# A change to a kernel

A Trainium2 kernel in raw Bass. Each change is traced through the code before it is run; then its result is given, and at the end why.

## The inputs

From the reference program:

~~~python
kernel_name = 'mk_sandwich_d1_jaxref_r8_9686e9'
~~~

The reference program's inputs, by name, type and shape:

~~~text
L0_attn_x: float32 [16, 512, 128]
L0_attn_norm_w: float32 [128]
L0_attn_norm_b: float32 [128]
L0_attn_in_proj_w: float32 [128, 512]
L0_attn_conv_w: float32 [256, 4]
L0_attn_conv_b: float32 [256]
L0_attn_x_proj_w: float32 [256, 160]
L0_attn_dt_proj_w: float32 [128, 256]
L0_attn_dt_proj_b: float32 [256]
L0_attn_A_log: float32 [256, 16]
L0_attn_D_param: float32 [256]
L0_attn_out_proj_w: float32 [256, 128]
L0_ffn_router_weight: float32 [16, 128]
L0_ffn_router_bias: float32 [16]
L0_ffn_gate_proj_bias: float32 [16, 256]
L0_ffn_up_proj_bias: float32 [16, 256]
L0_ffn_down_proj_bias: float32 [16, 128]
L0_ffn_gate_proj_blocks: uint8 [16, 256, 64]
L0_ffn_gate_proj_scales: uint8 [16, 256, 4]
L0_ffn_up_proj_blocks: uint8 [16, 256, 64]
L0_ffn_up_proj_scales: uint8 [16, 256, 4]
L0_ffn_down_proj_blocks: uint8 [16, 128, 128]
L0_ffn_down_proj_scales: uint8 [16, 128, 8]
~~~

## The kernel

This version passes the check below. Parts that the changes do not touch are left out, as marked.

~~~python
import math
from contextlib import ExitStack
import concourse.bass as bass
from concourse import mybir
F32, BF16, I32, U32, U8 = (mybir.dt.float32, mybir.dt.bfloat16, mybir.dt.int32,
                           mybir.dt.uint32, mybir.dt.uint8)
F8 = mybir.dt.float8e4
ALU = mybir.AluOpType
ACT = mybir.ActivationFunctionType
AX = mybir.AxisListType
P = 128
NB, L, DM = 16, 512, 128
DI, NS, TAPS = 256, 16, 4
HALF = DI // P
JT = L // P
TOKENS = NB * L
NE, FI, TOPK = 16, 256, 4
# ... lines 18 to 24 left out
ID, WEIGHT = 3 * DM // 2, 3 * DM // 2 + 1
# ... lines 26 to 28 left out
def build(nc, x, norm_w, norm_b, in_w, conv_w, conv_b, xp_w, dt_w, dt_b, a_log, d_par, out_w,
# ... lines 30 to 35 left out
    with ExitStack() as ctx:
        def sb(name, shape, dt=F32):
            return ctx.enter_context(nc.sbuf_tensor(name, shape, dt))
        keep = dict(
            ident=sb("ident", [P, P]), identb=sb("identb", [P, P], BF16),
# ... lines 41 to 44 left out
            dtw=sb("dtw", [P, DI]), ow=sb("ow", [P, HALF, DM]), a_neg=sb("a_neg", [P, HALF, NS]),
            nw=sb("nw", [P, 1]), nbias=sb("nbias", [P, 1]), cb=sb("cb", [P, HALF]),
# ... lines 47 to 52 stand in the diff
            tab_e=sb("tab_e", [1, NT], I32), tab_r=sb("tab_r", [1, NT], I32),
            hs_wd=sb("hs_wd", [P, 4 * HALF * L]),
            cs_bd=sb("cs_bd", [P, 2 * GROUP * L]),
            bds=sb("bds", [96, NE * DM], BF16), bs3=sb("bs3", [P, 3, NE], BF16),
            base=sb("base", [P, NE]), ebase=sb("ebase", [P, NE]), iota_e=sb("iota_e", [P, NE]),
# ... lines 58 to 63 left out
def setup_phase(nc, keep, norm_w, norm_b, in_w, conv_w, conv_b, xp_w, dt_w, dt_b, a_log, d_par,
                out_w, rt_w, rt_b, d_bias):
    ident, identb = keep["ident"], keep["identb"]
    with ExitStack() as ctx:
        def sb(name, shape, dt=F32):
            return ctx.enter_context(nc.sbuf_tensor(name, shape, dt))
        def sem(name):
# ... lines 71 to 77 stand in the diff
        @block.sync
        def _(sp):
            def load(dst, src, slow=False):
                sp.dma_start(dst, src, allow_slow_non_contiguous=slow).then_inc(w_in, 16)
# ... lines 82 to 96 left out
            sp.wait_ge(w_in, NW * 16)
        @block.gpsimd
        def _(pool):
            nc.gpsimd.memset(ident[:], 0.0).then_inc(made, 1)
            pool.wait_ge(made, 1)
            nc.gpsimd.affine_select(out=ident[:], in_=ident[:], compare_op=ALU.not_equal,
                                    fill=1.0, base=0, pattern=[[-1, P]],
                                    channel_multiplier=1).then_inc(made, 1)
            pool.wait_ge(made, 2)
            nc.gpsimd.tensor_copy(identb[:], ident[:]).then_inc(made, 1)
            nc.gpsimd.iota(keep["iota_e"][:], [[1, NE]], base=0, channel_multiplier=0,
                           allow_small_or_imprecise_dtypes=True).then_inc(made, 1)
            pool.wait_ge(made, 4)
            nc.gpsimd.tensor_scalar(keep["ebase"][:], keep["iota_e"][:], float(REGION), None,
                                    ALU.mult).then_inc(made, 1)
            pool.wait_ge(made, 5)
            nc.gpsimd.tensor_copy(keep["base"][:], keep["ebase"][:]).then_inc(made, 1)
            sel, tri = keep["sel"], keep["tri"]
            nc.gpsimd.memset(sel[:], 0.0).then_inc(sel_made, 1)
            nc.gpsimd.memset(tri[:], 0.0).then_inc(sel_made, 1)
            nc.gpsimd.memset(keep["onesb"][:], 1.0)
            nc.gpsimd.memset(keep["bds"][:], 0.0)
# ... lines 119 to 125 stand in the diff
                nc.gpsimd.affine_select(out=sel[:], in_=sel[:], compare_op=ALU.not_equal,
                                        fill=1.0, base=-32 * part, pattern=[[-1, NS], [0, P]],
                                        channel_multiplier=1).then_inc(sel_made, 1)
            nc.gpsimd.affine_select(out=tri[:], in_=tri[:], compare_op=ALU.is_ge, fill=1.0,
                                    base=0, pattern=[[-1, P]], channel_multiplier=1)
            for part, at, size in ((0, 32, 32), (1, 32, 64), (1, 64, 32)):
                pool.wait_ge(sel_made, 6 + (part == 1 and at == 64))
                ins = nc.gpsimd.affine_select(
                    out=less[:, part, at:at + size], in_=less[:, part, at:at + size],
                    compare_op=ALU.not_equal, fill=-1.0, base=0, pattern=[[-1, size]],
# ... lines 136 to 141 stand in the diff
            nc.vector.tensor_reduce(ow_sum[:], keep["ow"][:], AX.X, ALU.add).then_inc(ow_done, 1)
            dve.wait_ge(ow_done, 1)
            nc.vector.tensor_scalar(ow_sum[:], ow_sum[:], 1.0 / DM, None, ALU.mult
# ... lines 145 to 156 left out
            dve.wait_ge(made, 3)
# ... lines 158 to 171 left out
            dve.wait_ge(a_exp, 1)
            nc.vector.tensor_scalar(keep["a_neg"][:], keep["a_neg"][:], -1.0, None, ALU.mult)
        @block.scalar
        def _(act):
            act.wait_ge(w_in, NW * 16)
            nc.scalar.activation(keep["a_neg"][:], keep["a_neg"][:], ACT.Exp).then_inc(a_exp, 1)
def mamba_phase(nc, keep, x, moe, b3_d, rows_d, x1_d, c_d):
    ident, identb = keep["ident"], keep["identb"]
    base, iota_e = keep["base"], keep["iota_e"]
# ... lines 181 to 183 left out
    with ExitStack() as ctx:
        def sb(name, shape, dt=F32):
            return ctx.enter_context(nc.sbuf_tensor(name, shape, dt))
        def bank(name):
            return ctx.enter_context(nc.psum_tensor(name, [P, 512], F32))
        def sem(name):
            return ctx.enter_context(nc.semaphore(name))
# ... lines 191 to 200 stand in the diff
        xs, sres = xsr[:, :, 0], xsr[:, :, 1]
        delta = sb("delta", [P, 2, HALF * L])
        du = sb("du", [P, 2, HALF, L])
# ... lines 204 to 210 stand in the diff
        hn = sb("hn", [P, JT, DM])
        hT = sb("hT", [P, L + TAPS - 1])
# ... lines 213 to 215 left out
        zt = sb("zt", [P, HALF * L])
# ... lines 217 to 219 left out
        hs = keep["hs_wd"][:].rearrange("p (r l) -> p r l", r=RING)
        hc = sb("hc", [P, RING, HALF * L])
# ... lines 222 to 246 stand in the diff
        free = dA[:].rearrange("p r l -> p (r l)")[0:1]
        spans = dict(cmp=NT * NE, ti=NT, ef=NT, valid=NT, rowf=NT, cnt=NE, cnti=NE, ntile=NE,
# ... lines 249 to 259 left out
        last_rows = {
            NB - 2: [spare[:, 0:WIDE], spare[:, WIDE:2 * WIDE],
                     du[:, 0].rearrange("p h l -> p (h l)").bitcast(BF16)[:, 0:WIDE]],
            NB - 1: [hc[:].rearrange("p r l -> p (r l)").bitcast(BF16)[:, k * WIDE:(k + 1) * WIDE]
# ... lines 264 to 269 stand in the diff
        codes_w = raw.bitcast(U32)[:, 0:1536]
        scl_w, scl8 = raw.bitcast(U32)[:, 1536:1632], raw.bitcast(U8)[:, 6144:6528]
        scl32 = raw.bitcast(I32)[:, 1632:2016]
        part = raw.bitcast(U32)[:, 2016:4064].rearrange("p (i c) -> p i c", i=4)
# ... lines 274 to 280 left out
        names = """loaded loaded_g loaded_u loaded_d link quant turned stored w_pool xa_in xb_in x1_ready x1_out
            pre var_ready r1_ready r12_ready m12_ready h_ready hT_ps hT_ready xs_ps xs_ready res_ps
# ... lines 283 to 297 stand in the diff
        def early(b, k):
            return isinstance(b, int) and b < k
        def late(b, k):
            return isinstance(b, int) and b >= NB - k
# ... lines 302 to 306 left out
        def _(sp):
            def load_x(b, dst, done):
                sp.dma_start(dst, x[bass.ds(b, 1)].rearrange("a (j p) c -> p (a j) c", p=P)
                             ).then_inc(S[done], 16)
            def store_x1(b):
                sp.wait_ge(S["x1_ready"], b + 1)
# ... lines 313 to 320 left out
                    sp.sem_inc(S["passed"], 1)
# ... lines 322 to 389 left out
        def _(act):
            def exp_ln_tables():
# ... lines 392 to 399 stand in the diff
                                     ).then_inc(S["r12_ready"], 1)
            def normal(dst, src, r, mr, done):
                for j in range(JT):
                    last = nc.scalar.activation(dst[:, j, :], src[:, j, :], ACT.Identity,
                                                scale=r[:, j:j + 1], bias=mr[:, j:j + 1])
                last.then_inc(done, 1)
# ... lines 406 to 410 left out
            def skip(b, p):
                act.wait_ge(S["xb_in"], b * 16 + 16)
                if not early(b, 1):
                    act.wait_ge(S["op_ps"], b)
                normal(xk, xb[:, p], rr1[:, p, 0], mr1[:, p, 0], S["skip_ready"])
# ... lines 416 to 422 stand in the diff
                nc.scalar.activation(hT[:, TAPS - 1:], pP[:], ACT.Identity, scale=nw[:],
                                     bias=nbias[:]).then_inc(S["hT_ready"], 1)
            def pre_xs(b, p, h):
# ... lines 426 to 428 left out
                nc.scalar.activation(lin[:, 0, h], pP[:], ACT.Identity,
                                     bias=cb[:, h:h + 1]).then_inc(S["xs_ready"], 1)
# ... lines 431 to 434 left out
            def pre_silu(b, p):
                act.wait_ge(S["xs_ready"], 2 * b + 2)
                act.wait_ge(S["sres_ready"], 2 * b + 2)
                if not early(b, 2):
                    act.wait_ge(S["y3_ready"], b - 1)
# ... lines 440 to 444 left out
            def pre_z(b, p, h):
# ... lines 446 to 448 left out
                nc.scalar.activation(zt[:, h * L:(h + 1) * L], pP[:], ACT.Identity,
                                     bias=dtb[:, h:h + 1]).then_inc(S["z_ready"], 1)
# ... lines 451 to 461 left out
            def pre_softplus(b, p):
                act.wait_ge(S["z_ready"], 2 * b + 2)
                nc.scalar.activation(az[:], zt[:], ACT.Abs).then_inc(S["pre_act"], 1)
# ... lines 465 to 472 left out
            def decay(b, p, n):
# ... lines 474 to 479 left out
                nc.scalar.activation(buf[:, 0:L], delta[:, p, 0:L], ACT.Exp,
# ... lines 481 to 492 stand in the diff
            def post_hi(b, p):
                act.wait_ge(S["xn_ready"], b + 1)
                if late(b, 1):
                    act.wait_ge(S["sc_done"], (NB - 2) * 256)
                elif not early(b, 1):
                    act.wait_ge(S["meta"], (b - 1) * META + 3)
# ... lines 499 to 514 stand in the diff
                act.wait_ge(S["turned"], c + 1)
                nc.scalar.activation(w_all[:, c * CW:(c + 1) * CW], wps[c % 2], ACT.Copy,
                                     scale=64.0).then_inc(S["stored"], 1)
            def pre(b, p, slot):
# ... lines 519 to 541 left out
                elif slot == 12:
                    pre_softplus_ln(b, p)
            def norm(b, p, slot):
                if slot == 9:
                    pre_r1(b, p)
# ... lines 547 to 564 stand in the diff
                    if ahead:
                        decay(*ahead)
                    if not early(b, 1):
                        post(b - 1, 1 - p, n)
# ... lines 569 to 609 left out
        def _(pool):
            def scaled_state(b, n):
# ... lines 612 to 618 left out
                nc.gpsimd.tensor_tensor(
                    hc[:, n % RING].rearrange("p (h l) -> p h l", h=HALF),
                    hs[:, n % RING].rearrange("p (h l) -> p h l", h=HALF),
                    cs[:, n % (2 * GROUP)].rearrange("p (o l) -> p o l", o=1).to_broadcast([P, HALF, L]),
                    ALU.mult).then_inc(S["hc_ready"], 1)
            def pre_shift(b, p):
# ... lines 625 to 631 stand in the diff
                nc.gpsimd.tensor_scalar(mr1[:, p], mr1[:, p], -1.0, None, ALU.mult
                                        ).then_inc(S["m12_ready"], 1)
# ... lines 634 to 640 stand in the diff
                nc.gpsimd.tensor_scalar(m3[:], m3[:], -1.0, None, ALU.mult
                                        ).then_inc(S["m3_ready"], 1)
            def scatter(b, p, k, j):
                words = rows[:].bitcast(U32)[:, p]
                if j == 0:
# ... lines 646 to 652 stand in the diff
                        pool.wait_ge(S["sc_done"], b * 256 + 64 * k)
# ... lines 654 to 661 stand in the diff
                        nc.gpsimd.tensor_scalar(idb[:], idb[:], TOPK * L, None, ALU.add
                                                ).then_inc(S["meta"], 1)
                c = j * TOPK + k
                nc.gpsimd.indirect_dma_start(
                    rows_d, bass.IndirectOffsetOnAxis(ap=slu[:, p, c:c + 1], axis=0),
                    words[:, j, :], None).then_inc(S["sc_done"], 16)
                if j == 0 and k == TOPK - 1:
                    pool.wait_ge(S["meta"], (b + 1) * META)
                    pool.sem_inc(S["passed"], 1)
# ... lines 671 to 677 stand in the diff
                    if k:
                        words = last_rows[b][k - 1].bitcast(U32).rearrange(
                            "p (j c) -> p j c", j=JT)
                    else:
# ... lines 682 to 689 stand in the diff
                        nc.gpsimd.indirect_dma_start(
                            rows_d, bass.IndirectOffsetOnAxis(ap=slu[:, p, c:c + 1], axis=0),
                            words[:, j, :], None).then_inc(S["sc_last"], 16)
                nc.gpsimd.tensor_scalar(idb[:], idb[:], TOPK * L, None, ALU.add
                                        ).then_inc(S["wide_done"], 1)
                pool.wait_ge(S["wide_done"], (b - NB + 3) * (2 * TOPK + 1))
            def batch(b, p):
                for n in range(NS):
                    scaled_state(b, n)
                    if n == 0 and late(b, 1):
# ... lines 700 to 702 left out
                        nc.gpsimd.iota(pad.bitcast(U32)[:, :, ID], [[0, 2]], base=NO_TOKEN,
                                       channel_multiplier=0).then_inc(S["pad_made"], 1)
# ... lines 705 to 731 left out
        def _(dve):
            def stats(src, sts, chain, at):
                for j in range(JT):
                    nc.vector.bn_stats(sts[:, j, :], src[:, j, :]).then_inc(chain, 1)
                dve.wait_ge(chain, at + JT)
                dve.sem_inc(S["passed"], 1)
            def aggregate(m, sts, done):
                for j in range(JT):
                    last = nc.vector.bn_aggr(m[:, j, :], sts[:, j, :])
                last.then_inc(done, 1)
            def pre_stats(b, p):
                dve.wait_ge(S["xa_in"], b * 16 + 16)
# ... lines 744 to 750 stand in the diff
                                               ).then_inc(S["delta_ready"], 1)
                dve.wait_ge(S["delta_ready"], b + 1)
                nc.vector.tensor_tensor(du[:, p].rearrange("p h l -> p (h l)"), delta[:, p],
                                        xs[:, p].rearrange("p h l -> p (h l)"), ALU.mult
                                        ).then_inc(S["du_ready"], 1)
            def drive(b, p, n):
# ... lines 757 to 762 left out
                nc.vector.tensor_tensor(
                    pD[:].rearrange("p (h l) -> p h l", h=HALF), du[:, p],
                    pB[n % 2][:].rearrange("p (o l) -> p o l", o=1).to_broadcast([P, HALF, L]),
                    ALU.mult).then_inc(S["dbu_ready"], 1)
            def scan(b, n):
# ... lines 768 to 772 left out
                nc.vector.tensor_tensor_scan(hs[:, n % RING], dA[:, n % RING], pD[:],
                                             0.0, ALU.mult, ALU.add).then_inc(S["h_done"], 1)
            def post_y(b, p):
                dve.wait_ge(S["hc_used"], (b + 1) * NS)
                if not early(b, 1):
# ... lines 778 to 787 stand in the diff
                    dve.wait_ge(S["x1_out"], b * 16)
                    dve.wait_ge(S["xn_ready"], b)
                for j in range(JT):
                    last = nc.vector.scalar_tensor_tensor(
# ... lines 792 to 811 stand in the diff
                dve.wait_ge(S["lg_ps"], b + 1)
                nc.vector.tensor_tensor(
                    lg[:], pQ[:, 0:JT * NE].rearrange("p (j e) -> p j e", e=NE),
                    rtb[:].rearrange("p (o e) -> p o e", o=1).to_broadcast([P, JT, NE]),
                    ALU.add).then_inc(S["lg_done"], 1)
                dve.wait_ge(S["lg_done"], b + 1)
                dve.sem_inc(S["passed"], 1)
                for j in range(JT):
                    last = nc.vector.max(top[:, j], lg[:, j])
                last.then_inc(S["top_ready"], 1)
                dve.wait_ge(S["top_ready"], b + 1)
                dve.sem_inc(S["passed"], 1)
                for j in range(JT):
# ... lines 825 to 855 stand in the diff
                    hp[:], hot[:],
# ... lines 857 to 875 stand in the diff
                steps = 0
                def step(ins):
                    ins.then_inc(S["link"], 1)
                for m in range(3):
                    dve.wait_ge(words[m], 16 * LOADS[m])
# ... lines 881 to 901 left out
                    for c in range(4 * m, 4 * m + 4):
# ... lines 903 to 906 left out
                        scale = scl32[:, c * 32:(c + 1) * 32].bitcast(F32).rearrange(
                            "p (b o) -> p b o", o=1).to_broadcast([P, 32, 16])
                        for t, src in enumerate((lo8, hi8)):
                            last = nc.vector.tensor_tensor(
                                pair[:, :, :, t],
                                src[:, c * CB:(c + 1) * CB].bitcast(F8).rearrange(
                                    "p (b k) -> p b k", k=16), scale, ALU.mult)
# ... lines 914 to 939 stand in the diff
                for n in range(NS):
# ... lines 941 to 950 left out
            nc.vector.tensor_scalar(keep["bu"][:], keep["bu"][:], 1.0, None, ALU.add)
            nc.vector.tensor_scalar(keep["bg"][:], keep["bg"][:], SIG_SCALE, None, ALU.mult)
            pre_stats(1, 1)
            pre_delta(0, 0)
            dve.wait_ge(S["stored"], CHUNKS)
# ... lines 956 to 969 stand in the diff
            nc.vector.tensor_copy(endi[:], keep["base"][0:1, :]).then_inc(S["end_ready"], 1)
# ... lines 971 to 1008 left out
        def _(pe):
            mm = nc.tensor.matmul
            def pre_hT(b, p):
# ... lines 1012 to 1017 stand in the diff
            def pre_in(b, p, h, taps):
# ... lines 1019 to 1081 left out
            def post_out(b):
# ... lines 1083 to 1092 left out
                last.then_inc(S["op_ps"], 1)
            def post_xnT(b):
                pe.wait_ge(S["xn_ready"], b + 1)
                if not late(b, 2):
                    pe.wait_ge(S["s_ready"], b + 3)
                for j in range(JT):
                    last = nc.tensor.transpose(pQ[:, j * P:(j + 1) * P], xn[:, j, :], ident[:])
                last.then_inc(S["xnT_ps"], 1)
            def post_logits(b):
                pe.wait_ge(S["xnT_ready"], b + 1)
                for j in range(JT):
# ... lines 1104 to 1109 stand in the diff
                for j in range(JT):
                    for i in range(j + 1):
                        mm(pQ[:, j * NE:(j + 1) * NE], (tri if i == j else onesb)[:],
# ... lines 1113 to 1140 left out
            def second_of(b, p, slot, pre, post):
                if pre and slot == 6:
                    pre_res(b + 1, 1 - p, 1)
                elif pre and slot == 8:
                    pre_dr(b + 1, 1 - p)
                elif pre and slot == 9:
                    pre_less(b + 1, 1 - p, 0, S["hi_ready"], S["mid_ps"])
# ... lines 1148 to 1155 stand in the diff
                    second = following(b, p, n, 2)
                    if second:
# ... lines 1158 to 1194 left out
def expert_phase(nc, keep, rows_d, yk_d, x1_d, out):
# ... lines 1196 to 1200 left out
    with ExitStack() as ctx:
        def sb(name, shape, dt=F32):
            return ctx.enter_context(nc.sbuf_tensor(name, shape, dt))
# ... lines 1204 to 1206 left out
        def sem(name):
            return ctx.enter_context(nc.semaphore(name))
# ... lines 1209 to 1233 left out
        def early(t, k):
            return isinstance(t, int) and t < k
        def late(t, k):
            return isinstance(t, int) and t >= NT - k
# ... lines 1238 to 1414 left out
        self.nc, self.keep, self.yk_d, self.x1_d, self.out = nc, keep, yk_d, x1_d, out
        self.sums, self.scattered, self.sums_free = sums, scattered, sums_free
        def sb(name, shape, dt=F32):
            return ctx.enter_context(nc.sbuf_tensor(name, shape, dt))
        def sem(name):
            return ctx.enter_context(nc.semaphore(name))
# ... lines 1421 to 1425 left out
        self.st, self.mv = sb("stc", [P, 2, JT, 6]), sb("mvc", [P, 2, JT, 2])
        self.lnv, self.rr = sb("lnvc", [P, 2, JT]), sb("rrc", [P, 2, JT])
# ... lines 1428 to 1442 left out
    def early(c, k):
        return isinstance(c, int) and c < k
# ... lines 1445 to 1467 left out
        nc, ident = self.nc, self.keep["ident"]
        for done, count in self.sums_free:
# ... lines 1470 to 1562 left out
~~~

## The check

Each version is built for the chip and then run in the instruction-level simulator with its race detector on. The run must end, and the outputs must be finite and agree with the reference within bounds. A version can fail by a data race, a semaphore race, a deadlock, NaN or inf, wrong values, a read of memory that it has not written, or a refusal by the build. The simulator fills memory that was never written with NaN and refuses most reads of bytes that still belong to an earlier tile.

## Change 1, to the kernel above

~~~diff
--- before.py
+++ after.py
@@ -47,6 +47,7 @@
             dtb=sb("dtb", [P, HALF]), dpar=sb("dpar", [P, HALF]), rtw=sb("rtw", [P, NE]),
             rtb=sb("rtb", [P, NE]), sel=sb("sel", [96, NS, P], BF16),
             tri=sb("tri", [P, P], BF16), onesb=sb("onesb", [P, P], BF16),
+            negb=sb("negb", [P, P], BF16),
             less=sb("less", [96, 2, 96], BF16), rep3=sb("rep3", [2 * NS, 3, 2 * NS]),
             eps2_col=sb("eps2_col", [P, 1]),
             eps_col=sb("eps_col", [P, 1]), one_col=sb("one_col", [P, 1]), dg=sb("dg", [P, HALF, P]),
@@ -71,7 +72,8 @@
             return ctx.enter_context(nc.semaphore(name))
         cw = sb("cw", [P, DI, TAPS])
         ow_sum, ow_done = sb("ow_sum", [P, HALF]), sem("ow_done")
-        made, w_in, a_exp, sel_made = (sem(n) for n in ("made", "w_in", "a_exp", "sel_made"))
+        made, w_in, a_exp, sel_made, neg_made = (
+            sem(n) for n in ("made", "w_in", "a_exp", "sel_made", "neg_made"))
         NW = 17
         bsp, bsr, bs_done = sb("bsp", [P, NE]), sb("bsr", [P, NE]), sem("bs_done")
         block = ctx.enter_context(nc.Block())
@@ -119,7 +121,8 @@
             nc.gpsimd.memset(keep["eps_col"][:], EPS)
             nc.gpsimd.memset(keep["one_col"][:], 1.0)
             nc.gpsimd.memset(keep["eps2_col"][:], EPS * EPS)
-            less = keep["less"]
+            less, negb = keep["less"], keep["negb"]
+            nc.gpsimd.memset(negb[:], 0.0).then_inc(neg_made, 1)
             nc.gpsimd.memset(less[:], 0.0).then_inc(sel_made, 1)
             for part in range(3):
                 pool.wait_ge(sel_made, 3 + part)
@@ -136,6 +139,9 @@
                     channel_multiplier=1)
                 if part == 1 and at == 32:
                     ins.then_inc(sel_made, 1)
+            pool.wait_ge(neg_made, 1)
+            nc.gpsimd.affine_select(out=negb[:], in_=negb[:], compare_op=ALU.not_equal, fill=-1.0,
+                                    base=0, pattern=[[-1, P]], channel_multiplier=1)
         @block.vector
         def _(dve):
             dve.wait_ge(w_in, NW * 16)
@@ -191,10 +197,10 @@
         wx, wc, xpw, xpw3, dtw, ow, a_neg, nw, nbias, cb, dtb, dg, rtw, rtb = (
             keep[n] for n in ("wx", "wc", "xpw", "xpw3", "dtw", "ow", "a_neg", "nw", "nbias",
                               "cb", "dtb", "dg", "rtw", "rtb"))
-        sel, tri, onesb, eps_col, one_col, eps2_col, less, rep3 = (
+        sel, tri, onesb, eps_col, one_col, eps2_col, less, rep3, negb = (
             keep[n] for n in ("sel", "tri", "onesb", "eps_col", "one_col", "eps2_col", "less",
-                                      "rep3"))
-        mv = sb("mv", [P, 2, JT, 2])
+                              "rep3", "negb"))
+        mv = sb("mv", [P, 4, JT, 2])
         rr1 = sb("rr1", [P, 2, 2, JT])
         mr1 = sb("mr1", [P, 2, 2, JT])
         xsr = sb("xsr", [P, 2, 2, HALF, L])
@@ -204,7 +210,6 @@
         bcs = sb("bcs", [96, 2, L], BF16)
         rows = sb("rows", [P, 2, JT, ROW], BF16)
         slu = sb("slu", [P, 2, JT * TOPK], U32)
-        wts = sb("wts", [P, 2, JT, TOPK])
         xa = sb("xa", [P, JT, DM])
         st = sb("st", [P, JT, 6])
         lnv = sb("lnv", [P, 2, JT])
@@ -222,25 +227,22 @@
         xb = sb("xb", [P, 2, JT, DM])
         y2 = sb("y2", [P, HALF * L])
         xk = sb("xk", [P, JT, DM])
-        st2, mv2, lnv2, rr2 = (sb("st2", [P, JT, 6]), sb("mv2", [P, JT, 2]), sb("lnv2", [P, JT]),
-                               sb("rr2", [P, JT]))
-        st3, mv3, lnv3, rr3 = (sb("st3", [P, JT, 6]), sb("mv3", [P, JT, 2]), sb("lnv3", [P, JT]),
-                               sb("rr3", [P, JT]))
+        ss2, lnv2, rr2 = sb("ss2", [P, JT]), sb("lnv2", [P, JT]), sb("rr2", [P, JT])
+        ss3, lnv3, rr3 = sb("ss3", [P, JT]), sb("lnv3", [P, JT]), sb("rr3", [P, JT])
+        sq = sb("sq", [P, DM])
         m3 = sb("m3", [P, JT])
         x1s = sb("x1s", [P, JT, DM])
         xn = sb("xn", [P, JT, DM])
         xnT = sb("xnT", [P, L])
-        rest = sb("rest", [P, JT, DM])
+        rest = zt[:, 0:JT * DM].rearrange("p (j c) -> p j c", j=JT)
         lg = sb("lg", [P, JT, NE])
         top = sb("top", [P, JT, 8])
         topi = sb("topi", [P, JT, 8], U32)
-        topf = sb("topf", [P, JT, TOPK])
         hot = sb("hot", [P, JT, TOPK, NE])
         picked = sb("picked", [P, JT, NE], BF16)
-        nmax, ex = sb("nmax", [P, JT]), sb("ex", [P, JT, TOPK])
-        sm, rc = sb("sm", [P, JT]), sb("rc", [P, JT])
+        nmax, ex = sb("nmax", [P, JT]), sb("ex", [P, 2, JT, TOPK])
+        sm, rc = sb("sm", [P, JT]), sb("rc", [P, 2, JT])
         hp = sb("hp", [P, JT, TOPK, NE])
-        slf = sb("slf", [P, JT * TOPK])
         idb = sb("idb", [P, JT], U32)
         pY = ctx.enter_context(nc.psum_tensor("pY", [P, HALF * L], F32))
         pB = [bank("pB0"), bank("pB1")]
@@ -264,6 +266,7 @@
                      for k in range(TOPK - 1)]}
         pD = ctx.enter_context(nc.psum_tensor("pD", [P, HALF * L], F32))
         pP, pQ = bank("pP"), bank("pQ")
+        topf = pQ[:, 3 * JT * NE:3 * JT * NE + JT * TOPK].rearrange("p (j k) -> p j k", j=JT)
         g_blk, g_scl, u_blk, u_scl, d_blk, d_scl, g_bias, u_bias = moe
         CB = CW // 2
         raw = keep["hs_wd"][:]
@@ -283,15 +286,15 @@
             sres_ready silu_ready dr_ps bc_ps dr_ready bcf_ready hi_ready mid_ps mid_ready lo_ps s_ready dt_ps z_ready
             ln_ready pre_act rs_act delta_ready du_ready
             b_ps da_ready c_out c_in0 c_in1 dbu_ready h_done hc_ready hc_used
-            skip_ready post y3_ready op_ps ov_ready or_ready xv_ready xr_ready
-            m3_ready xn_ready xnT_ps xnT_ready rhi_ready rr_ready rmid_ready rows_ready lg_ps lg_done
+            skip_ready post y3_ready op_ps or_ready xr_ready
+            m3_ready xn_ready xnT_ps xnT_ready rhi_ready rest_ps rr_ready rmid_ready low_ps rows_ready lg_ps lg_done
             m_ready ex_ready rk_ps rk_done slots_ready post_act sc_done meta
-            passed shift shift3 wts_ready top_ready nm_ready
+            passed shift shift3 rc_ready top_ready nm_ready
             end_ready t_made t_link pad_made padded b3_out bd_in copied wide_done sc_last""".split()
         S = {n: sem(n) for n in names}
         block = ctx.enter_context(nc.Block())
-        PRE, POST, META = 4, 16, 9
-        POST_ACT = 2
+        PRE, POST, META = 4, 6, 9
+        POST_ACT = 4
         def schedule(eng, batch):
             for b in range(NB):
                 batch(b, b % 2)
@@ -392,8 +395,8 @@
                 nc.scalar.preload_act_table_set("natural_log_exp_and_others")
             def pre_r1(b, p):
                 act.wait_ge(S["var_ready"], b + 1)
-                nc.scalar.activation(lnv[:, 0], mv[:, p, :, 1], ACT.Ln, bias=eps_col[:])
-                nc.scalar.activation(lnv[:, 1], mv[:, p, :, 1], ACT.Ln, bias=eps2_col[:],
+                nc.scalar.activation(lnv[:, 0], mv[:, b % 4, :, 1], ACT.Ln, bias=eps_col[:])
+                nc.scalar.activation(lnv[:, 1], mv[:, b % 4, :, 1], ACT.Ln, bias=eps2_col[:],
                                      scale=1.0 + EPS).then_inc(S["rs_act"], 1)
                 act.wait_ge(S["rs_act"], b + 1)
                 nc.scalar.activation(rr1[:, p], lnv[:], ACT.Exp, scale=-0.5
@@ -416,7 +419,7 @@
             def post_xn(b):
                 act.wait_ge(S["m3_ready"], b + 1)
                 if not early(b, 1):
-                    act.wait_ge(S["rr_ready"], b)
+                    act.wait_ge(S["low_ps"], b)
                 normal(xn, x1s, rr3, m3, S["xn_ready"])
             def pre_hT(b, p):
                 act.wait_ge(S["hT_ps"], b + 1)
@@ -481,12 +484,27 @@
                                      scale=a_neg[:, 0, n:n + 1])
                 nc.scalar.activation(buf[:, L + 1:], delta[:, p, L + 1:], ACT.Exp,
                                      scale=a_neg[:, 1, n:n + 1]).then_inc(S["da_ready"], 1)
-            def post_rstd(b, ready, v, l, r, done, k):
-                act.wait_ge(ready, b + 1)
-                nc.scalar.activation(l[:], v[:, :, 1], ACT.Ln, bias=eps_col[:]
+            def post_rstd(b, ss, l, r, done, k):
+                act.wait_ge(S["post_act"], POST_ACT * b + k)
+                nc.scalar.activation(l[:], ss[:], ACT.Ln, bias=eps_col[:], scale=1.0 / DM
                                      ).then_inc(S["post_act"], 1)
-                act.wait_ge(S["post_act"], POST_ACT * b + k)
+                act.wait_ge(S["post_act"], POST_ACT * b + k + 1)
                 nc.scalar.activation(r[:], l[:], ACT.Exp, scale=-0.5).then_inc(done, 1)
+            def post_o(b):
+                act.wait_ge(S["op_ps"], b + 1)
+                for j in range(JT):
+                    last = nc.scalar.activation(sq[:], pQ[:, j * DM:(j + 1) * DM], ACT.Square,
+                                                accum_out=ss2[:, j:j + 1])
+                last.then_inc(S["post_act"], 1)
+                post_rstd(b, ss2, lnv2, rr2, S["or_ready"], 1)
+            def post_x(b):
+                act.wait_ge(S["x1_ready"], b + 1)
+                for j in range(JT):
+                    last = nc.scalar.activation(sq[:], x1s[:, j], ACT.Square, scale=-1.0,
+                                                bias=mv[:, b % 4, j, 0:1],
+                                                accum_out=ss3[:, j:j + 1])
+                last.then_inc(S["post_act"], 1)
+                post_rstd(b, ss3, lnv3, rr3, S["xr_ready"], 3)
             def post_xnT(b, p):
                 act.wait_ge(S["xnT_ps"], b + 1)
                 nc.scalar.activation(xnT[:], pQ[:], ACT.Copy).then_inc(S["xnT_ready"], 1)
@@ -499,16 +517,27 @@
                 nc.scalar.activation(rows[:, p, :, 0:DM], xn[:], ACT.Copy
                                      ).then_inc(S["rhi_ready"], 1)
             def post_mid(b, p):
-                act.wait_ge(S["rr_ready"], b + 1)
-                nc.scalar.activation(rows[:, p, :, DM:2 * DM], rest[:], ACT.Copy
-                                     ).then_inc(S["rmid_ready"], 1)
-            def post_exp(b):
+                if late(b, 1):
+                    act.wait_ge(S["rr_ready"], 1)
+                    nc.scalar.activation(rows[:, p, :, DM:2 * DM], rest, ACT.Copy
+                                         ).then_inc(S["rmid_ready"], 1)
+                else:
+                    act.wait_ge(S["rest_ps"], b + 1)
+                    nc.scalar.activation(
+                        rows[:, p, :, DM:2 * DM], pP[:].rearrange("p (j c) -> p j c", j=JT),
+                        ACT.Copy).then_inc(S["rmid_ready"], 1)
+            def post_lo(b, p):
+                act.wait_ge(S["low_ps"], b + 1)
+                nc.scalar.activation(
+                    rows[:, p, :, 2 * DM:3 * DM], pP[:].rearrange("p (j c) -> p j c", j=JT),
+                    ACT.Copy).then_inc(S["rows_ready"], 1)
+            def post_exp(b, p):
                 act.wait_ge(S["top_ready"], b + 1)
                 nc.scalar.activation(nmax[:], top[:, :, 0], ACT.Copy, scale=-1.0
                                      ).then_inc(S["nm_ready"], 1)
                 act.wait_ge(S["nm_ready"], b + 1)
                 for j in range(JT):
-                    last = nc.scalar.activation(ex[:, j], top[:, j, 0:TOPK], ACT.Exp,
+                    last = nc.scalar.activation(ex[:, p, j], top[:, j, 0:TOPK], ACT.Exp,
                                                 bias=nmax[:, j:j + 1])
                 last.then_inc(S["ex_ready"], 1)
             def store_weights(c):
@@ -547,18 +576,21 @@
                 elif slot == 15:
                     pre_norm(b, p)
             def post(b, p, slot):
-                if slot == 6:
-                    post_rstd(b, S["ov_ready"], mv2, lnv2, rr2, S["or_ready"], 1)
+                if slot == 5:
+                    post_o(b)
                 elif slot == 8:
-                    post_rstd(b, S["xv_ready"], mv3, lnv3, rr3, S["xr_ready"], 2)
+                    post_x(b)
                 elif slot == 10:
                     post_xn(b)
                 elif slot == 11:
                     post_xnT(b, p)
                     post_hi(b, p)
+                elif slot == 13:
+                    post_mid(b, p)
                 elif slot == 14:
-                    post_exp(b)
-                    post_mid(b, p)
+                    post_exp(b, p)
+                elif slot == 15 and not late(b, 1):
+                    post_lo(b, p)
             def batch(b, p):
                 for n in range(NS):
                     ahead = following(b, p, n, AHEAD)
@@ -625,7 +657,7 @@
                 pool.wait_ge(S["r12_ready"], b + 1)
                 pool.sem_inc(S["passed"], 1)
                 nc.gpsimd.tensor_tensor(
-                    mr1[:, p], mv[:, p, :, 0].rearrange("p (o j) -> p o j", o=1).to_broadcast(
+                    mr1[:, p], mv[:, b % 4, :, 0].rearrange("p (o j) -> p o j", o=1).to_broadcast(
                         [P, 2, JT]), rr1[:, p], ALU.mult).then_inc(S["shift"], 1)
                 pool.wait_ge(S["shift"], b + 1)
                 pool.sem_inc(S["passed"], 1)
@@ -634,7 +666,7 @@
             def post_shift(b):
                 pool.wait_ge(S["xr_ready"], b + 1)
                 pool.sem_inc(S["passed"], 1)
-                nc.gpsimd.tensor_tensor(m3[:], mv3[:, :, 0], rr3[:], ALU.mult
+                nc.gpsimd.tensor_tensor(m3[:], mv[:, b % 4, :, 0], rr3[:], ALU.mult
                                         ).then_inc(S["shift3"], 1)
                 pool.wait_ge(S["shift3"], b + 1)
                 pool.sem_inc(S["passed"], 1)
@@ -646,7 +678,7 @@
                     if k == 0:
                         pool.wait_ge(S["rows_ready"], b + 1)
                         pool.wait_ge(S["slots_ready"], b + 1)
-                        pool.wait_ge(S["wts_ready"], b + 1)
+                        pool.wait_ge(S["rc_ready"], b + 1)
                         pool.sem_inc(S["passed"], 1)
                         nc.gpsimd.tensor_copy(words[:, :, ID], idb[:]).then_inc(S["meta"], 1)
                     else:
@@ -654,8 +686,8 @@
                         pool.sem_inc(S["passed"], 1)
                         nc.gpsimd.tensor_scalar(words[:, :, ID], words[:, :, ID], 1, None,
                                                 ALU.add).then_inc(S["meta"], 1)
-                    nc.gpsimd.tensor_copy(words[:, :, WEIGHT].bitcast(F32), wts[:, p, :, k]
-                                          ).then_inc(S["meta"], 1)
+                    nc.gpsimd.tensor_tensor(words[:, :, WEIGHT].bitcast(F32), ex[:, p, :, k],
+                                            rc[:, p], ALU.mult).then_inc(S["meta"], 1)
                     pool.wait_ge(S["meta"], b * META + 2 * k + 2)
                     pool.sem_inc(S["passed"], 1)
                     if k == TOPK - 1:
@@ -671,7 +703,7 @@
             def scatter_wide(b, p):
                 pool.wait_ge(S["rows_ready"], b + 1)
                 pool.wait_ge(S["slots_ready"], b + 1)
-                pool.wait_ge(S["wts_ready"], b + 1)
+                pool.wait_ge(S["rc_ready"], b + 1)
                 for i, k in enumerate((1, 2, 3, 0)):
                     pool.wait_ge(S["copied"],
                                  (TOPK - 1) * (b - NB + 2) + min(i + 1, TOPK - 1))
@@ -682,8 +714,8 @@
                         words = rows[:].bitcast(U32)[:, p]
                     nc.gpsimd.tensor_scalar(words[:, :, ID], idb[:], k, None, ALU.add
                                             ).then_inc(S["wide_done"], 1)
-                    nc.gpsimd.tensor_copy(words[:, :, WEIGHT].bitcast(F32), wts[:, p, :, k]
-                                          ).then_inc(S["wide_done"], 1)
+                    nc.gpsimd.tensor_tensor(words[:, :, WEIGHT].bitcast(F32), ex[:, p, :, k],
+                                            rc[:, p], ALU.mult).then_inc(S["wide_done"], 1)
                     pool.wait_ge(S["wide_done"], (b - NB + 2) * (2 * TOPK + 1) + 2 * i + 2)
                     for j in range(JT):
                         c = j * TOPK + k
@@ -744,7 +776,7 @@
                 if not early(b, 2):
                     dve.wait_ge(S["skip_ready"], b - 1)
                 stats(xa, st, S["pre"], b * PRE)
-                aggregate(mv[:, p], st, S["var_ready"])
+                aggregate(mv[:, b % 4], st, S["var_ready"])
             def pre_delta(b, p):
                 dve.wait_ge(S["ln_ready"], b + 1)
                 nc.vector.scalar_tensor_tensor(delta[:, p], zt[:], 0.0, az[:], ALU.max, ALU.add
@@ -778,10 +810,6 @@
                     dve.wait_ge(S["op_ps"], b)
                 nc.vector.tensor_tensor(y2[:], sres[:, p].rearrange("p h l -> p (h l)"), pY[:],
                                         ALU.mult).then_inc(S["y3_ready"], 1)
-            def post_o(b):
-                dve.wait_ge(S["op_ps"], b + 1)
-                stats(pQ[:].rearrange("p (j c) -> p j c", j=JT), st2, S["post"], b * POST)
-                aggregate(mv2, st2, S["ov_ready"])
             def post_x1(b, p):
                 dve.wait_ge(S["or_ready"], b + 1)
                 if not early(b, 1):
@@ -792,20 +820,17 @@
                         x1s[:, j], pQ[:, j * DM:(j + 1) * DM], rr2[:, j:j + 1], xb[:, p, j],
                         ALU.mult, ALU.add)
                 last.then_inc(S["x1_ready"], 1)
-                dve.wait_ge(S["x1_ready"], b + 1)
-                stats(x1s, st3, S["post"], b * POST + 4)
-                aggregate(mv3, st3, S["xv_ready"])
             def post_xn(b):
                 dve.wait_ge(S["xr_ready"], b + 1)
-                nc.vector.scalar_tensor_tensor(m3[:], mv3[:, :, 0], -1.0, rr3[:], ALU.mult,
+                nc.vector.scalar_tensor_tensor(m3[:], mv[:, b % 4, :, 0], -1.0, rr3[:], ALU.mult,
                                                ALU.mult).then_inc(S["m3_ready"], 1)
             def post_rest(b, p):
                 dve.wait_ge(S["rhi_ready"], b + 1)
-                nc.vector.tensor_tensor(rest[:], xn[:], rows[:, p, :, 0:DM], ALU.subtract
+                nc.vector.tensor_tensor(rest, xn[:], rows[:, p, :, 0:DM], ALU.subtract
                                         ).then_inc(S["rr_ready"], 1)
             def post_lo(b, p):
                 dve.wait_ge(S["rmid_ready"], b + 1)
-                nc.vector.tensor_tensor(rows[:, p, :, 2 * DM:3 * DM], rest[:],
+                nc.vector.tensor_tensor(rows[:, p, :, 2 * DM:3 * DM], rest,
                                         rows[:, p, :, DM:2 * DM], ALU.subtract
                                         ).then_inc(S["rows_ready"], 1)
             def post_top(b):
@@ -825,31 +850,35 @@
                     last = nc.vector.max_index(topi[:, j], top[:, j], lg[:, j])
                 last.then_inc(S["post"], 1)
             def post_hot(b):
-                dve.wait_ge(S["post"], b * POST + 9)
-                nc.vector.tensor_copy(topf[:], topi[:, :, 0:TOPK]).then_inc(S["post"], 1)
-                dve.wait_ge(S["post"], b * POST + 10)
+                dve.wait_ge(S["post"], b * POST + 1)
+                nc.vector.tensor_copy(topf, topi[:, :, 0:TOPK]).then_inc(S["post"], 1)
+                dve.wait_ge(S["post"], b * POST + 2)
                 hotf = hot[:].rearrange("p j k e -> p (j k) e")
                 nc.vector.tensor_tensor(
                     hotf, iota_e[:].rearrange("p (o e) -> p o e", o=1).to_broadcast(
                         [P, JT * TOPK, NE]),
-                    topf[:].rearrange("p j (k o) -> p (j k) o", o=1).to_broadcast(
+                    topf.rearrange("p j (k o) -> p (j k) o", o=1).to_broadcast(
                         [P, JT * TOPK, NE]), ALU.is_equal).then_inc(S["post"], 1)
-                dve.wait_ge(S["post"], b * POST + 11)
+                dve.wait_ge(S["post"], b * POST + 3)
                 with nc.allow_low_precision(reason="sums of at most one 1: exact in bf16"):
                     nc.vector.tensor_reduce(picked[:], hot[:].rearrange("p j k e -> p j e k"),
                                             AX.X, ALU.add).then_inc(S["m_ready"], 1)
-            def post_sum(b):
+            def post_sum(b, p):
                 pos = pQ[:, 2 * JT * NE:3 * JT * NE].rearrange("p (j e) -> p j e", e=NE)
                 dve.wait_ge(S["ex_ready"], b + 1)
-                nc.vector.tensor_reduce(sm[:], ex[:], AX.X, ALU.add).then_inc(S["post"], 1)
+                if late(b, 1):
+                    dve.wait_ge(S["sc_done"], (NB - 2) * 256)
+                elif not early(b, 1):
+                    dve.wait_ge(S["meta"], (b - 1) * META + 3)
+                nc.vector.tensor_reduce(sm[:], ex[:, p], AX.X, ALU.add).then_inc(S["post"], 1)
                 dve.wait_ge(S["rk_ps"], b + 1)
                 nc.vector.tensor_tensor(
                     pos, pQ[:, 0:JT * NE].rearrange("p (j e) -> p j e", e=NE),
                     base[:].rearrange("p (o e) -> p o e", o=1).to_broadcast([P, JT, NE]),
                     ALU.add).then_inc(S["post"], 1)
-                dve.wait_ge(S["post"], b * POST + 12)
-                nc.vector.reciprocal(rc[:], sm[:]).then_inc(S["post"], 1)
-                dve.wait_ge(S["post"], b * POST + 13)
+                dve.wait_ge(S["post"], b * POST + 4)
+                nc.vector.reciprocal(rc[:, p], sm[:]).then_inc(S["rc_ready"], 1)
+                dve.wait_ge(S["post"], b * POST + 5)
                 nc.vector.tensor_tensor(base[:], base[:], pQ[:, JT * NE:(JT + 1) * NE], ALU.add
                                         ).then_inc(S["post"], 1)
                 nc.vector.tensor_tensor(
@@ -857,19 +886,9 @@
                     pos.rearrange("p j (o e) -> p j o e", o=1).to_broadcast(
                         [P, JT, TOPK, NE]), ALU.mult).then_inc(S["rk_done"], 1)
                 dve.wait_ge(S["rk_done"], b + 1)
-                nc.vector.tensor_reduce(slf[:], hp[:].rearrange("p j k e -> p (j k) e"), AX.X,
-                                        ALU.add).then_inc(S["post"], 1)
-            def post_slots(b, p):
-                if late(b, 1):
-                    dve.wait_ge(S["sc_done"], (NB - 2) * 256)
-                elif not early(b, 1):
-                    dve.wait_ge(S["meta"], (b - 1) * META + 3)
-                dve.wait_ge(S["post"], b * POST + 16)
-                nc.vector.tensor_copy(slu[:, p], slf[:]).then_inc(S["slots_ready"], 1)
-                nc.vector.tensor_tensor(
-                    wts[:, p], ex[:],
-                    rc[:].rearrange("p (j o) -> p j o", o=1).to_broadcast([P, JT, TOPK]),
-                    ALU.mult).then_inc(S["wts_ready"], 1)
+                with nc.allow_low_precision(reason="sums of one whole number: exact in uint32"):
+                    nc.vector.tensor_reduce(slu[:, p], hp[:].rearrange("p j k e -> p (j k) e"),
+                                            AX.X, ALU.add).then_inc(S["slots_ready"], 1)
             def unpack():
                 words = [S["loaded_g"], S["loaded_u"], S["loaded_d"]]
                 W = 4 * CB // 4
@@ -914,26 +933,18 @@
                         last.then_inc(S["quant"], 1)
             def light(b, p, n):
                 if not early(b, 1):
-                    if n == 5:
-                        post_o(b - 1)
-                    elif n == 7:
+                    if n == 7:
                         post_x1(b - 1, 1 - p)
                     elif n == 13:
                         post_top(b - 1)
+                        post_hot(b - 1)
                     elif n == 15:
-                        post_sum(b - 1)
+                        post_sum(b - 1, 1 - p)
                 if n == 9 and not late(b, 2):
                     pre_stats(b + 2, p)
             def heavy(b, p, n):
-                if not early(b, 1):
-                    if n == 2:
-                        post_y(b - 1, 1 - p)
-                    elif n == 13:
-                        post_hot(b - 1)
-                        post_rest(b - 1, 1 - p)
-                    elif n == 15:
-                        post_slots(b - 1, 1 - p)
-                        post_lo(b - 1, 1 - p)
+                if n == 2 and not early(b, 1):
+                    post_y(b - 1, 1 - p)
                 if n == 13 and not late(b, 1):
                     pre_delta(b + 1, 1 - p)
             def batch(b, p):
@@ -956,14 +967,12 @@
             drive(0, 0, 0)
             schedule(dve, batch)
             post_y(NB - 1, 1)
-            post_o(NB - 1)
             post_x1(NB - 1, 1)
             post_xn(NB - 1)
             post_top(NB - 1)
             post_hot(NB - 1)
             post_rest(NB - 1, 1)
-            post_sum(NB - 1)
-            post_slots(NB - 1, 1)
+            post_sum(NB - 1, 1)
             post_lo(NB - 1, 1)
             dve.wait_ge(S["t_made"], 2)
             dve.wait_ge(S["slots_ready"], NB)
@@ -1012,6 +1021,8 @@
                 pe.wait_ge(S["h_ready"], b + 1)
                 if not early(b, 1):
                     pe.wait_ge(S["z_ready"], 2 * b)
+                if not early(b, 2):
+                    pe.wait_ge(S["rows_ready"], b - 1)
                 for j in range(JT):
                     last = nc.tensor.transpose(pP[:, j * P:(j + 1) * P], hn[:, j, :], ident[:])
                 last.then_inc(S["hT_ps"], 1)
@@ -1104,6 +1115,20 @@
                     last = mm(pQ[:, j * NE:(j + 1) * NE], xnT[:, j * P:(j + 1) * P], rtw[:],
                               start=True, stop=True)
                 last.then_inc(S["lg_ps"], 1)
+            def subtract_parts(b, p, parts):
+                mm(pP[:], ident[:], xn[:].rearrange("p j c -> p (j c)"), start=True, stop=False)
+                for part in range(parts):
+                    last = mm(pP[:].rearrange("p (j c) -> p j c", j=JT), negb[:],
+                              rows[:, p, :, part * DM:(part + 1) * DM], start=False,
+                              stop=(part == parts - 1))
+                return last
+            def post_rest(b, p):
+                pe.wait_ge(S["rhi_ready"], b + 1)
+                pe.wait_ge(S["z_ready"], 2 * min(b + 3, NB))
+                subtract_parts(b, p, 1).then_inc(S["rest_ps"], 1)
+            def post_low(b, p):
+                pe.wait_ge(S["rmid_ready"], b + 1)
+                subtract_parts(b, p, 2).then_inc(S["low_ps"], 1)
             def post_rank(b):
                 pe.wait_ge(S["m_ready"], b + 1)
                 pe.wait_ge(S["lg_done"], b + 1)
@@ -1148,8 +1173,12 @@
                 elif pre and slot == 10:
                     pre_less(b + 1, 1 - p, 1, S["mid_ready"], S["lo_ps"])
                     pre_dt(b + 1, 1 - p, 1)
+                elif post and slot == 12 and not late(b - 1, 1):
+                    post_rest(b - 1, 1 - p)
                 elif post and slot == 14:
                     post_rank(b - 1)
+                    if not late(b - 1, 1):
+                        post_low(b - 1, 1 - p)
             def batch(b, p):
                 pre, post = not late(b, 1), not early(b, 1)
                 for n in range(NS):
~~~

### Trace

1. The diff, in order.
- `negb` [P, P] BF16 is added. `neg_made` orders its memset before its `affine_select`.
- `mv` grows from 2 to 4 slots, indexed `b % 4`.
- `wts`, `mv2`, `mv3`, `st2`, `st3`, `topf` and `slf` leave SBUF. `ss2`, `ss3` and `sq` arrive, `rest` becomes a view of `zt`, and `ex` and `rc` get two slots.
- `topf` moves to `pQ` columns 192 to 207.
- Semaphores `ov_ready`, `xv_ready` and `wts_ready` go. `rest_ps`, `low_ps` and `rc_ready` come. POST goes 16 to 6 and POST_ACT 2 to 4.
- ACT gains `post_o`, `post_x` and `post_lo`, and `post_mid` now reads `pP`.
- Pool multiplies `ex` by `rc` straight into the weight word.
- DVE loses `post_o`, the stats in `post_x1`, and `post_slots`. `slu` is reduced directly.
- PE `pre_hT` gains a `rows_ready` wait. PE gains `post_rest` at slot 12 and `post_low` at slot 14, both into `pP`.

2. `negb`: all 128 columns are memset, `neg_made` reaches 1, then the select writes -1 on the diagonal. Both instructions sit inside the setup block. Closed by `pool.wait_ge(neg_made, 1)`.

3. Do the POST counts balance? Per batch the increments are: `max_index` 1, `topf` copy 2, `hotf` 3, `sm` 4, `pos` 5, `base` 6. The waits are 1, 2, 3, 4 (before the reciprocal, so `sm` is written) and 5 (before the reads of `pos`). For b = 1 the range is 7 to 12. These agree with POST = 6.

4. POST_ACT: squares of o 1, Ln 2, squares of x 3, Ln 4. `post_rstd(..., 1)` waits 4b+1 then 4b+2; `post_rstd(..., 3)` waits 4b+3 then 4b+4. They balance. The sum for `ss3` uses (mean - x1), where the mean of x stands in for the mean of x1. That holds if the added term has zero mean over channels; `ow_sum` scaled by 1/DM in setup points to a centred `ow`, though its use is in left-out lines.

5. `topf` in `pQ`: DVE writes it after `lg_done` and reads it in `hotf`. PE next enters the bank in `post_rank`, after `m_ready`, which follows wait POST+3. ACT's `pQ` reader `post_xnT` finished before the logits. That closes the bank question. The Trainium skill's PSUM page requires 4-byte writes, and `topf` is FP32.

6. `ex` and `rc` slots: the weight product in Pool reads `rc` after `rc_ready`. Does it have `ex`? The reciprocal follows `sm`, which follows `ex_ready`, so yes. Reuse of `rc[:, p]` two batches later waits `meta >= (b-1)*META+3` in `post_sum`. For item b-2 the last weight write is count 8 of its nine, at (b-2)*9+8, below (b-1)*9+3. Closed for `rc`. ACT's rewrite of `ex[:, p]` comes at slot 14, after `post_hi`'s identical wait at slot 11 on the same engine.

7. The new chain on `pP`. PE `post_rest(b)` has:
`pe.wait_ge(S["rhi_ready"], b + 1)` and `pe.wait_ge(S["z_ready"], 2 * min(b + 3, NB))`.
`z_ready` rises once per h in `pre_z`, so twice per item; `pre_softplus` waits `2 * b + 2`, which confirms it. Thus `post_rest(0)` waits 6, meaning both halves of items 0, 1 and 2. In batch 1 the pre stage works on item 2 (`pre_dt(b + 1, 1 - p, 1)` at slot 10) and the post stage on item 0 (slot 12). Taken alone this wait is consistent.

8. The new wait in PE `pre_hT(b)`:
`if not early(b, 2): pe.wait_ge(S["rows_ready"], b - 1)`.
For which item is b? The neighbours `h_ready, b + 1` and `z_ready, 2 * b` show it is the item being transposed. Item 0 and item 1 skip the wait. Item 2 waits `rows_ready >= 1`.

9. Who raises `rows_ready` to 1? The ordinary increment is now ACT `post_lo(0)`, called by `post` at slot 15 of batch 1 (`post(b - 1, 1 - p, n)`). The DVE `post_lo` runs only for NB - 1 after `schedule`. ACT `post_lo(0)` waits `low_ps >= 1`. That comes from PE `post_low(0)` at slot 14 of batch 1, which waits `rmid_ready >= 1`, which comes from ACT `post_mid(0)`, which waits `rest_ps >= 1`, which comes from PE `post_rest(0)`.

10. Could `pre_hT(2)` come after those on PE's queue? Its call line is left out, but the data chain decides: `post_rest(0)` needs `z_ready >= 6`. The last two increments are `pre_z(2)`, reading item 2's dt product. That product is made from item 2's inputs, beginning with hT: `pre_hT` transposes `hn`, ACT writes `hT`, and the in-projection follows. So hT(2) precedes z(2), and z(2) precedes `post_rest(0)`. Is there an escape in the `min`? NB is 16, so min(3, 16) = 3, and none exists.

11. The cycle: `pre_hT(2)` waits `rows_ready` 1; that needs `low_ps` 1; that needs `rmid_ready` 1; that needs `rest_ps` 1; that needs `z_ready` 6; that needs `pre_hT(2)`. Queue order repeats it: `pre_res(b + 1)` at slot 6 and `pre_dt(b + 1)` at slot 10 precede `post_rest(b - 1)` at 12 in the same PE stream, while the PE stream stands at `pre_hT(2)`. A middle trip has the same form: hT(8) needs rows of item 6, and `post_rest(6)` needs `z_ready` 18, which includes item 8. The `pP` write this wait would guard, before hT(2), belongs to an item whose post stage has not begun.

12. Does another engine break it? Before the change `rows_ready` came from DVE without any `pP` use and `pre_hT` did not wait on it, so no cycle existed. Nothing printed adds another increment.

13. Remaining places. `rest` over `zt` is written only for the last item, after the pre stages have ended. `post_xn` waits `low_ps >= b` before rewriting `xn`, which covers both PE readers. Each matmul in `subtract_parts` pairs equal dtypes (FP32 with FP32, BF16 with BF16) and covers one bank of 512 columns; `start=True` is on the first alone. The `slu` reduction is under `allow_low_precision`. SBUF shrinks overall.

14. Weighing: the counts, slots and banks close. The wait in `pre_hT` asks for rows of the item two behind, whose PE work waits for this same item's z. The cycle is met at item 2 on every schedule, before any output can be compared. The forecast is a deadlock.

Verdict before the run: it deadlocks (chance of passing: 4 in 100).

### Result

The version deadlocked.

~~~text
DeadlockException: Deadlock detected!
simulate(): machine quiescent with 46 timeline(s) still parked — deadlock:
  core 0 I-221: parked on SemWait { wait: SyncWait { sync_type: semaphore, id: 156, ant_name: Some("hc_ready"), wait_mode: sem_ge_imm, wait_value: Some(20), wait_reg: None }, receive_overhead_ns: 0 }
  core 0 I-3090: parked on SemWait { wait: SyncWait { sync_type: semaphore, id: 157, ant_name: Some("hc_used"), wait_mode: sem_ge_imm, wait_value: Some(15), wait_reg: None }, receive_overhead_ns: 35 }
  core 0 I-5504: parked on SemWait { wait: SyncWait { sync_type: semaphore, id: 149, ant_name: Some("b_ps"), wait_mode: sem_ge_imm, wait_value: Some(20), wait_reg: None }, receive_overhead_ns: 11 }
  core 0 I-773: parked on SemWait { wait: SyncWait { sync_type: semaphore, id: 126, ant_name: Some("hT_ps"), wait_mode: sem_ge_imm, wait_value: Some(3), wait_reg: None }, receive_overhead_ns: 8 }
  core 0 I-8375: parked on SemWait { wait: SyncWait { sync_type: semaphore, id: 173, ant_name: Some("rows_ready"), wait_mode: sem_ge_imm, wait_value: Some(1), wait_reg: None }, receive_overhead_ns: 29 }
[cut]
~~~

## Trying a fix

Steps 8 to 11 found this. The message confirms it: I-8375 is parked on `rows_ready` 1, the wait of `pre_hT(2)`, and I-773 on `hT_ps` 3, that call's increment. The wait must name item b - 3, whose rows left `pP` one batch earlier.

~~~diff
--- before.py
+++ after.py
@@ -1022,6 +1022,6 @@
                 if not early(b, 1):
                     pe.wait_ge(S["z_ready"], 2 * b)
-                if not early(b, 2):
-                    pe.wait_ge(S["rows_ready"], b - 1)
+                if not early(b, 3):
+                    pe.wait_ge(S["rows_ready"], b - 2)
                 for j in range(JT):
                     last = nc.tensor.transpose(pP[:, j * P:(j + 1) * P], hn[:, j, :], ident[:])
~~~

`pre_hT(3)` now waits for `rows_ready` 1, raised after item 0's last read of `pP`. That read needs `z_ready` 6, so only items 0 to 2, and the cycle opens. `pP` stays guarded: `post_rest(0)` follows z of item 2 and precedes hT of item 3. The space total is unchanged. The risk is a second fault in the rest of the change, such as a slot order in left-out lines or a race over `sq`. Chance of passing: 83 in 100.

The patched version failed with a data race.

~~~text
RaceCondition: Single-core race (core 0)
WRITE(sq) without proper synchronization with prior op WRITE(sq) which is Activation instruction #123, but this WRITE is only synchronized with Activation instructions through #116.
Prior Instruction I-793 : ACT Activation wait:S[op_ps]>=1 out=[dt.float32@sq_set:[[128, 128], [1, 128]], dt.float32@ss2_set:[[4, 128], [1, 1]]] in=[dt.float32@pQ_set:[[512, 128], [1, 128]], 0, 1, 0] func=ActivationFunctionType.Square 
Current Instruction I-794 : ACT Activation out=[dt.float32@sq_set:[[128, 128], [1, 128]], dt.float32@ss2_set+1:[[4, 128], [1, 1]]] in=[dt.float32@pQ_set+128:[[512, 128], [1, 128]], 0, 1, 0] func=ActivationFunctionType.Square 
~~~

### A second try, on top of the first

The first fault is gone: batch 1 was blocked before, and the run now reports another fault of the change. I-793 and I-794 are both Square activations of `post_o`, for j = 0 and j = 1. Each writes the whole of `sq`; their sums go to different columns of `ss2`. The second write knows instructions only through #116, but needs #123, and no wait stands between the turns. The change brought `sq` in as one shared [P, DM] scratch; `post_x` repeats the slip. A repair has to separate the four writes of a loop. Waits would need new `post_act` counts, so a slice of `sq` per j is the smaller cure. Between the two loops `post_rstd` already waits on `post_act` 4b + 1 and 4b + 3, after the last square, so both may share the four slices.

~~~diff
--- before.py
+++ after.py
@@ -230,5 +230,5 @@
         ss2, lnv2, rr2 = sb("ss2", [P, JT]), sb("lnv2", [P, JT]), sb("rr2", [P, JT])
         ss3, lnv3, rr3 = sb("ss3", [P, JT]), sb("lnv3", [P, JT]), sb("rr3", [P, JT])
-        sq = sb("sq", [P, DM])
+        sq = sb("sq", [P, JT, DM])
         m3 = sb("m3", [P, JT])
         x1s = sb("x1s", [P, JT, DM])
@@ -494,5 +494,5 @@
                 act.wait_ge(S["op_ps"], b + 1)
                 for j in range(JT):
-                    last = nc.scalar.activation(sq[:], pQ[:, j * DM:(j + 1) * DM], ACT.Square,
+                    last = nc.scalar.activation(sq[:, j], pQ[:, j * DM:(j + 1) * DM], ACT.Square,
                                                 accum_out=ss2[:, j:j + 1])
                 last.then_inc(S["post_act"], 1)
@@ -501,5 +501,5 @@
                 act.wait_ge(S["x1_ready"], b + 1)
                 for j in range(JT):
-                    last = nc.scalar.activation(sq[:], x1s[:, j], ACT.Square, scale=-1.0,
+                    last = nc.scalar.activation(sq[:, j], x1s[:, j], ACT.Square, scale=-1.0,
                                                 bias=mv[:, b % 4, j, 0:1],
                                                 accum_out=ss3[:, j:j + 1])
~~~

Within a loop the outputs no longer overlap, and across loops the `post_act` waits order them. `sq` grows by 1536 bytes a partition; `rest` alone gave back 2048, and the change's whole balance was about 1600 bytes less, so the space should suffice narrowly. The counts stay as they were. The remaining risk is a later race or a wrong value in parts that neither run reached, chiefly around `pP` and the last items. Chance of passing: 80 in 100.

The patched version passed the check.

The last run confirms both patches together; the race hunks were never run without the new wait, and the version was not run on a chip. Together they cure the cycle and the race, giving up only 1536 bytes a partition. Try 1's "one batch earlier" rests on the left-out call of `pre_hT`. Try 2's "Waits would need new `post_act` counts" is too strong: a separate semaphore would serve. Both loops that write `sq` are mended.

## Why change 1 failed

The rule that decides the deadlock comes from the code: no wait in a cycle can be met before another in it. The skill's page on hangs names an unsatisfiable set of semaphore waits as a cause, so a chip would hang too (not run). Before the change the post stage's remainders lay in the SBUF tile `rest` and did not touch `pP`, so for `pP` the transpose needed only its `z_ready` wait.

The second rule is the race check's: two overlapping writes to SBUF need an order it can see, even on one engine and even when, as in the printed lines, nothing reads the buffer. Before the change `stats` wrote a slice of its own for each j.

The trace in hindsight. The forecast was right about the deadlock; steps 7, 8 and 11 decided it, and their values recount correctly. Step 10 worked without the left-out call line of `pre_hT`, by data dependence, and the first message bears it out. Step 11's "whose post stage has not begun" rests on that unseen slot and stays unproved.

Step 13 offers its list as the remaining places, and step 14 lets the rest close, but neither examines `sq[:]`, which four activations in each loop overwrite with no wait between them. Step 4 counts the increments after those loops and does not look inside them. The deadlock hid this race until the first patch. Step 4's zero-mean argument rests on left-out lines; the patched version's outputs agree with the reference within bounds, which fits it without proving it.

To carry over. When a buffer-reuse wait is added to a pipelined stage, write out which item's count it needs and follow that item's producers back; here one of them waited for the very item about to start, and a wait one item older broke the cycle. Then check new scratch buffers for overlapping writes that no wait orders, such as the turns of one loop, even where nothing reads them.
